# A change to a kernel

A Trainium2 kernel in Tile for eight cores. Each change is traced through the code before it is run; then its result is given, and at the end why.

## The inputs

From the reference program:

~~~python
kernel_name = 'mk_prb_d1_jaxref_r4_fc8c6e'
_drawn_inputs = setup_float32
def setup_float32(seed: int=0):
    np.random.seed(seed)
    _w = jnp.asarray
    def _L0_attn_setup():
        import jax, jax.numpy as jnp
        import numpy as np
        H = 16
        D_IN = 512
        D_H = D_IN // H
        key = jax.random.key(0)
        k1, k2, k3 = jax.random.split(key, 3)
        b, L = (2, 512)
        x = jax.random.normal(k1, (b, L, D_IN), dtype=jnp.float32)
        W_qkv = jax.random.normal(k2, (3 * D_IN, D_IN), dtype=jnp.float32) * D_IN ** (-0.5)
        W_o = jax.random.normal(k3, (D_IN, D_IN), dtype=jnp.float32) * D_IN ** (-0.5)
        return {'x': x, 'W_qkv': W_qkv, 'W_o': W_o}
    _L0_attn_in = _L0_attn_setup()
    def _L0_ffn_setup():
        import jax, jax.numpy as jnp
        import numpy as np
        EPS = 1e-06
        Q_B = 128.0
        def layer_norm(x):
            mean = jnp.mean(x, axis=-1, keepdims=True)
            var = jnp.var(x, axis=-1, keepdims=True)
            return (x - mean) / jnp.sqrt(var + EPS)
        def absmax_quant(x):
            gamma = jnp.max(jnp.abs(x), axis=-1, keepdims=True)
            x_hat = jnp.clip(x * Q_B / gamma, -Q_B + EPS, Q_B - EPS)
            return x_hat * gamma / Q_B
        def ternarize_weights(w):
            gamma = jnp.mean(jnp.abs(w))
            return jnp.sign(jnp.round(w / (gamma + EPS))) * gamma
        def bitlinear(x, w):
            xn = layer_norm(x)
            x_hat = xn + jax.lax.stop_gradient(absmax_quant(xn) - xn)
            w_hat = w + jax.lax.stop_gradient(ternarize_weights(w) - w)
            return jnp.einsum('bsd,od->bso', x_hat, w_hat)
        key = jax.random.key(0)
        k1, k2, k3 = jax.random.split(key, 3)
        B, S, D = (4, 512, 512)
        x = jax.random.normal(k1, (B, S, D), dtype=jnp.float32)
        w_fc = jax.random.normal(k2, (4 * D, D), dtype=jnp.float32) / np.sqrt(D)
        w_proj = jax.random.normal(k3, (D, 4 * D), dtype=jnp.float32) / np.sqrt(4 * D)
        return {'x': x, 'w_fc': w_fc, 'w_proj': w_proj}
    _L0_ffn_in = _L0_ffn_setup()
    _d = {'L0_attn_x': _L0_attn_in['x'], 'L0_attn_W_qkv': _L0_attn_in['W_qkv'], 'L0_attn_W_o': _L0_attn_in['W_o'], 'L0_ffn_w_fc': _L0_ffn_in['w_fc'], 'L0_ffn_w_proj': _L0_ffn_in['w_proj']}
    _x0 = _d['L0_attn_x']
    _d['L0_attn_x'] = jax.random.normal(jax.random.fold_in(jax.random.key(0), 1), (8, 1024, 512), dtype=_x0.dtype)
    del _x0
    return _d
def setup_float32(seed=0):
    import zlib
    import numpy as np
    out = dict(_drawn_inputs(seed))
    spreads = {}
    factors = {}
    for name, (base, spread) in spreads.items():
        noise = np.random.default_rng([zlib.crc32(name.encode()), seed]).standard_normal(out[name].shape)
        drawn = base * np.exp(spread * noise) if base else spread * noise
        out[name] = jnp.asarray(drawn.astype(out[name].dtype))
    for name, factor in factors.items():
        out[name] = (out[name] * factor).astype(out[name].dtype)
    return out
def setup_inputs():
    return {k: jnp.asarray(v).astype(jnp.bfloat16) for k, v in setup_float32(0).items()}
~~~

## The kernel

This version passes the check below.

~~~python
from concourse import bass, mybir
from concourse.masks import make_identity
F32, BF16 = mybir.dt.float32, mybir.dt.bfloat16
AF, ALU, AX = mybir.ActivationFunctionType, mybir.AluOpType, mybir.AxisListType
ET = mybir.EngineType
ALL8 = [list(range(8))]
CORES = ("core_a", "core_b", "hbm")
def input_shard_spec():
    return {
        "L0_attn_x": (CORES, None, None),
        "L0_ffn_w_fc": (CORES, None),
        "L0_ffn_w_proj": (None, CORES),
    }
def kernel(tc, ins, outs):
    nc = tc.nc
    x, wqkv, wo = ins["L0_attn_x"], ins["L0_attn_W_qkv"], ins["L0_attn_W_o"]
    wfc, wproj, out = ins["L0_ffn_w_fc"], ins["L0_ffn_w_proj"], outs[0]
    S32 = 32 ** -0.5
    with (
        tc.sbuf_pool(name="per", bufs=1) as per,
        tc.sbuf_pool(name="ov", bufs=1) as ov,
        tc.sbuf_pool(name="wk", bufs=2) as wk,
        tc.psum_pool(name="ps", bufs=3) as ps,
        tc.psum_pool(name="pm", bufs=1) as pm,
        tc.tile_pool(name="dr", bufs=1, space=bass.MemoryType.DRAM) as dr,
        tc.manual_schedule(engines={ET.PE, ET.Activation, ET.DVE, ET.Pool, ET.SP}),
    ):
        x_sb = per.tile([128, 2, 4, 512], BF16, name="x_sb")
        xnT = per.tile([128, 4, 1024], BF16, name="xnT")
        s2b = per.tile([128, 1024], F32, name="s2b")
        woT = per.tile([128, 4, 512], BF16, name="woT")
        wfcA = per.tile([128, 8, 1024], BF16, name="wfcA")
        wpA = per.tile([128, 8, 1024], BF16, name="wpA")
        KT = per.tile([128, 12 * 342], BF16, name="KT")
        V33 = per.tile([128, 32, 4, 33], BF16, name="V33")
        O = per.tile([128, 8, 512], BF16, name="O")
        ident = per.tile([128, 128], BF16, name="ident")
        ones_b = per.tile([128, 128], BF16, name="ones_b")
        ones_f = per.tile([128, 128], F32, name="ones_f")
        mv = per.tile([128, 8, 2], F32, name="mv")
        r1 = per.tile([128, 8], F32, name="r1")
        nmr1 = per.tile([128, 8], F32, name="nmr1")
        s2 = per.tile([128, 8], F32, name="s2")
        s2p = per.tile([128, 2, 8], BF16, name="s2p")
        tmp8 = per.tile([128, 8], F32, name="tmp8")
        part = per.tile([128, 2], F32, name="part")
        partA = per.tile([128, 8, 2], F32, name="partA")
        psm = per.tile([128, 2], F32, name="psm")
        ngam = per.tile([128, 2], F32, name="ngam")
        thr = per.tile([128, 2], F32, name="thr")
        nthr = per.tile([128, 2], F32, name="nthr")
        eps5 = per.tile([128, 1], F32, name="eps5")
        m2 = per.tile([128, 4, 2], F32, name="m2")
        bq = per.tile([128, 4], F32, name="bq")
        negC = per.tile([128, 4], F32, name="negC")
        blk = per.tile([128, 4], BF16, name="blk")
        eps6 = per.tile([128, 1], F32, name="eps6")
        Rb = per.tile([128, 512], F32, name="Rb")
        off = [0]
        def early(shape, name, at=None):
            n = 2
            for s in shape[1:]:
                n *= s
            if at is not None:
                return ov.tile(shape, BF16, name=name, offset=at)
            t = ov.tile(shape, BF16, name=name, offset=off[0])
            off[0] += (n + 31) // 32 * 32
            return t
        wraw = early([128, 12, 512], "wraw")
        wT = early([128, 4, 1536], "wT")
        QN = early([128, 12 * 342], "QN")
        woraw = early([128, 4, 512], "woraw")
        wfraw = early([128, 2, 512], "wfraw")
        wpraw = early([128, 4, 256], "wpraw")
        wfT = early([128, 4, 256], "wfT")
        wpT = early([128, 2, 512], "wpT")
        wfq = early([128, 1024], "wfq", 8192)
        wpq = early([128, 1024], "wpq", 10240)
        Vc = early([128, 32, 128], "Vc", 0)
        sqs = early([128, 2, 1024], "sq")
        dg = early([128, 8, 128], "dg")
        vsb2 = [early([114, 1536], f"vsb{i}") for i in range(2)]
        xr = x[0].rearrange("(jh p a) d -> jh p a d", jh=2, a=4)
        wr = wqkv.rearrange("(et p) d -> p et d", p=128)
        nc.sync.dma_start(out=x_sb[:, 0, 0:2], in_=xr[0, :, 0:2])
        nc.scalar.dma_start(out=x_sb[:, 0, 2:4], in_=xr[0, :, 2:4])
        nc.sync.dma_start(out=wraw[:, 0:4], in_=wr[:, 0:4])
        nc.scalar.dma_start(out=wraw[:, 4:8], in_=wr[:, 4:8])
        nc.sync.dma_start(out=wraw[:, 8:12], in_=wr[:, 8:12])
        nc.sync.dma_start(out=x_sb[:, 1], in_=xr[1])
        nc.sync.dma_start(out=wfraw[:], in_=wfc.rearrange("(k p) d -> p k d", p=128))
        nc.sync.dma_start(out=wpraw[:], in_=wproj.rearrange("(k p) f -> p k f", p=128))
        nc.sync.dma_start(out=woraw[:], in_=wo.rearrange("(k p) d -> p k d", p=128))
        nc.scalar.preload_act_table_set("natural_log_exp_and_others")
        make_identity(nc, ident[:])
        nc.vector.memset(ones_b[:], 1.0)
        nc.vector.memset(ones_f[:], 1.0)
        nc.vector.memset(eps5[:], 1e-5)
        nc.vector.memset(blk[:], 0.0)
        for b in range(4):
            nc.vector.memset(blk[32 * b : 32 * b + 32, b : b + 1], 1.0)
        nc.vector.memset(eps6[:], 1e-6)
        nc.vector.memset(V33[:, :, :, 32:33], 1.0)
        early_ps = [True]
        mi_n, hold = [0], [False]
        def mi(shape, dt, name):
            if early_ps[0]:
                return ps.tile(shape, dt, name=name, tag="s")
            mi_n[0] += 1
            tag = "mb" if hold[0] or mi_n[0] % 2 else "ma"
            return pm.tile(shape, dt, name=name, tag=tag, bufs=1)
        def mm(o, l, r, st, sp):
            nc.tensor.matmul(o, lhsT=l, rhs=r, start=st, stop=sp)
        def copy(eng, o, i):
            if eng is nc.scalar:
                nc.scalar.activation(o, i, AF.Copy)
            else:
                eng.tensor_copy(o, i)
        xn_tiles = {}
        def ln_half(jh):
            c = slice(4 * jh, 4 * jh + 4)
            for a in range(4):
                st = wk.tile([128, 6], F32, name="bst")
                nc.vector.bn_stats(st[:], x_sb[:, jh, a])
                nc.vector.bn_aggr(mv[:, 4 * jh + a], st[:])
            v = mv[:, c, 1]
            nc.scalar.activation(tmp8[:, c], v, AF.Ln, bias=eps5[:])
            nc.scalar.activation(r1[:, c], tmp8[:, c], AF.Exp, scale=-0.5)
            nc.vector.scalar_tensor_tensor(nmr1[:, c], mv[:, c, 0], -1.0, r1[:, c], ALU.mult, ALU.mult)
            for a in range(4):
                t = 4 * jh + a
                xn = wk.tile([128, 512], BF16, name="xn", bufs=4)
                nc.vector.tensor_scalar(xn[:], x_sb[:, jh, a], r1[:, t : t + 1], nmr1[:, t : t + 1], ALU.mult, ALU.add)
                xn_tiles[jh, a] = xn
        def ln2():
            nc.vector.tensor_tensor(s2[:], r1[:], r1[:], ALU.mult)
            nc.vector.tensor_tensor(s2[:], s2[:], mv[:, :, 1], ALU.mult)
            nc.scalar.activation(s2[:], s2[:], AF.Ln, bias=eps6[:])
            nc.scalar.activation(s2[:], s2[:], AF.Exp, scale=-0.5)
            nc.vector.tensor_copy(s2p[:, 0], s2[:])
            nc.vector.tensor_tensor(s2p[:, 1], s2[:], s2p[:, 0], ALU.subtract)
        def s2bc(jh):
            p = mi([128, 4, 128], F32, "pmb")
            for i in range(2):
                d = dg[:, 4 * i : 4 * i + 4]
                nc.vector.tensor_tensor(d, ident[:].unsqueeze(1).to_broadcast([128, 4, 128]),
                                        s2p[:, i, 4 * jh : 4 * jh + 4].unsqueeze(2).to_broadcast([128, 4, 128]), ALU.mult)
                mm(p[:], ones_b[:], d, i == 0, i == 1)
            nc.vector.tensor_copy(s2b[:].rearrange("q (jh p a) -> q jh a p", jh=2, a=4)[:, jh], p[:])
        def xT(jh, a0, dst, engs, pool=None):
            p = mi([128, 2, 4, 128], BF16, "pmt")
            for i in range(2):
                for dc in range(4):
                    nc.tensor.transpose(p[:, i, dc], xn_tiles[jh, a0 + i][:, dc * 128 : dc * 128 + 128], ident[:])
            d = dst[:].rearrange("q dc (jh p a) -> q jh a dc p", jh=2, a=4)
            for i in range(2):
                copy(engs[i], d[:, jh, a0 + i], p[:, i])
        def wtrans(et0, eng):
            p = mi([128, 2, 4, 128], BF16, "pmw")
            for i in range(2):
                for dc in range(4):
                    nc.tensor.transpose(p[:, i, dc], wraw[:, et0 + i, dc * 128 : dc * 128 + 128], ident[:])
            copy(eng, wT[:].rearrange("q dc (et e) -> q et dc e", e=128)[:, et0 : et0 + 2], p[:])
        bounds = [0, 86, 171, 257, 342]
        qk_eng = [0]
        def qkproj(ch, et0, engs):
            t0, t1 = bounds[ch], bounds[ch + 1]
            n = t1 - t0
            p = mi([128, 2, 2, 86], F32, "pmq")
            for qk in range(2):
                for e in range(2):
                    for dc in range(4):
                        b = 341 * qk
                        mm(p[:, qk, e, :n], wT[:, dc, (et0 + e) * 128 : (et0 + e) * 128 + 128],
                           xnT[:, dc, b + t0 : b + t1], dc == 0, dc == 3)
            for qk, dst in ((0, QN), (1, KT)):
                d = dst[:].rearrange("q (t e) -> q e t", e=12)[:, et0 : et0 + 2, t0:t1]
                copy(engs[qk], d, p[:, qk, :, :n])
        def norms(ch):
            sq = sqs
            q, k = QN[:, 1024 * ch : 1024 * ch + 1024], KT[:, 4 + 1024 * ch : 1028 + 1024 * ch]
            nc.vector.tensor_tensor(sq[:, 0], q, q, ALU.mult)
            nc.vector.tensor_tensor(sq[:, 1], k, k, ALU.mult)
            p = mi([128, 2, 8, 4], F32, "pmn")
            for i in range(2):
                for t in range(8):
                    mm(p[:, i, t], sq[:, i, 128 * t : 128 * t + 128], blk[:], True, True)
            nm = wk.tile([128, 2], F32, name="nm", bufs=1)
            nc.vector.tensor_reduce(nm[:], p[:].rearrange("p i t b -> p i (t b)"), AX.X, ALU.max)
            dq = wk.tile([128, 2, 128], BF16, name="dq", bufs=1)
            for i in range(2):
                nc.vector.tensor_scalar(dq[:, i], ident[:], nm[:, i : i + 1], None, ALU.mult)
            p = mi([128, 2, 128], F32, "pmd")
            mm(p[:], ones_b[:], dq[:], True, True)
            nc.vector.tensor_reduce(m2[:, ch], p[:], AX.X, ALU.max)
            e = bq[:, ch : ch + 1]
            nc.vector.tensor_scalar(e, m2[:, ch, 0:1], m2[:, ch, 1:2], 1e-30, ALU.mult, ALU.add)
            nc.scalar.activation(e, e, AF.Ln)
            nc.scalar.activation(e, e, AF.Exp, scale=0.5)
            nc.vector.tensor_scalar(e, e, -1.02 * S32, 70.0, ALU.mult, ALU.add)
            nc.vector.tensor_scalar(negC[:, ch : ch + 1], e, 0.0, None, ALU.min)
        qd = {}
        QR = {}
        def qstore(ch):
            t = dr.tile([128, 1024], BF16, name=f"qd{ch}")
            nc.sync.dma_start(out=t[:], in_=QN[:, 1024 * ch : 1024 * ch + 1024])
            qd[ch] = t
        def qload(ch, qc):
            t = per.tile([128, 2, 1024], BF16, name="QR", bufs=4)
            src = qd[ch][:].rearrange("(a d) j -> d a j", a=4)
            for rg in range(4):
                nc.sync.dma_start(out=t[32 * rg : 32 * rg + 32], in_=src[:, 2 * qc : 2 * qc + 2])
            QR[ch, qc] = t
        vd = dr.tile([342, 1536], BF16, name="vd")
        vsbs = {}
        def vproj(vt, ec):
            if ec == 0:
                vsbs[vt] = vsb2[vt % 2]
            p = mi([114, 512], F32, "pmv")
            tk = 682 + 114 * vt
            for dc in range(4):
                mm(p[:], xnT[:, dc, tk : tk + 114], wT[:, dc, ec * 512 : ec * 512 + 512], dc == 0, dc == 3)
            nc.vector.tensor_copy(vsbs[vt][:, ec * 512 : ec * 512 + 512], p[:])
            if ec == 2:
                nc.sync.dma_start(out=vd[114 * vt : 114 * vt + 114], in_=vsbs[vt][:])
                h0, h1 = ((0, 10), (10, 20), (20, 32))[vt]
                vf = vd[:].flatten()[1024 : 1024 + 16384 * 32].rearrange("(hh p e) -> p hh e", p=128, e=128)
                nc.sync.dma_start(out=Vc[:, h0:h1], in_=vf[:, h0:h1])
                nc.gpsimd.tensor_copy(V33[:, h0:h1, :, 0:32], Vc[:, h0:h1].rearrange("q h (b d) -> q h b d", b=4))
        Pt = {}
        def step(segs):
            P = per.tile([128, 4, 512], BF16, name="P", bufs=6)
            w = 512 // len(segs)
            h0 = segs[0][1]
            for pair in range(2):
                s = ps.tile([128, 2, 512], F32, name="s", tag="s")
                for n, (c, h, half) in enumerate(segs):
                    q = QR[h // 4, min(c, 1)]
                    jq = 256 * (h % 4) + (128 if c == 3 else 0)
                    j = 4 + 256 * h + 128 * half
                    for i in range(2):
                        b = 2 * pair + i
                        sl = slice(32 * b, 32 * b + 32)
                        rhs = q[sl, :, jq : jq + 256] if c == 0 else q[sl, (0, 0, 1, 1)[c], jq : jq + w]
                        mm(s[:, i, n * w : n * w + w], KT[sl, j : j + 128], rhs, True, True)
                nc.scalar.activation(P[:, 2 * pair : 2 * pair + 2], s[:], AF.Exp, scale=S32, bias=negC[:, h0 // 4 : h0 // 4 + 1])
            for n, (c, h, half) in enumerate(segs):
                Pt[c, h, half] = (P, n * w, w)
        tiles_of = {0: (0, 1, 2, 3), 1: (4, 5), 2: (6,), 3: (7,)}
        def pv(c, hs):
            ts = tiles_of[c]
            p = mi([128, 4, 33], F32, "pmo")
            n = 0
            for h in hs:
                for i in range(len(ts)):
                    for half in range(2):
                        P, o, w = Pt[c, h, half]
                        for b in range(4):
                            mm(p[:, n], P[:, b, o + 128 * i : o + 128 * i + 128], V33[:, 2 * h + half, b],
                               half == 0 and b == 0, half == 1 and b == 3)
                    n += 1
            rl = wk.tile([128, 4, 1], F32, name="rl")
            nc.vector.reciprocal(rl[:, :n], p[:, :n, 32:33])
            if len(hs) == 1:
                o, q, l = O[:, ts[0] : ts[0] + n, 32 * hs[0] : 32 * hs[0] + 32], p[:, :n, 0:32], rl[:, :n]
            else:
                o = O[:, ts[0], 32 * hs[0] : 32 * hs[0] + 32 * n].rearrange("q (h d) -> q h d", h=n)
                q, l = p[:, :n, 0:32], rl[:, :n]
            nc.vector.tensor_tensor(o, q, l.to_broadcast([128, n, 32]), ALU.mult)
        hT = None
        def ffn1(ft, t2):
            r, k = ft // 2, ft % 2
            p = mi([128, 512], F32, "pmf")
            for dc in range(4):
                mm(p[:], wfcA[:, r, dc * 256 + 128 * k : dc * 256 + 128 * k + 128], xnT[:, dc, 512 * t2 : 512 * t2 + 512], dc == 0, dc == 3)
            nc.vector.tensor_tensor(hT[:, ft, 512 * t2 : 512 * t2 + 512], p[:], s2b[:, 512 * t2 : 512 * t2 + 512], ALU.mult)
        AA, VV = (nc.scalar, nc.scalar), (nc.vector, nc.vector)
        ln_half(0)
        for i in range(4):
            wtrans(2 * i, nc.scalar)
        xT(0, 0, xnT, VV)
        xT(0, 2, xnT, VV)
        for i in range(4, 6):
            wtrans(2 * i, nc.scalar)
        for i in range(6):
            qkproj(0, 2 * i, AA)
        ln_half(1)
        qstore(0)
        qload(0, 0)
        xT(1, 0, xnT, AA)
        xT(1, 2, xnT, AA)
        nc.vector.tensor_reduce(part[:, 0:1], wfraw[:], AX.XY, ALU.add, apply_absolute_value=True)
        nc.vector.tensor_reduce(part[:, 1:2], wpraw[:], AX.XY, ALU.add, apply_absolute_value=True)
        def g_exchange():
            with tc.collective(replica_groups=ALL8, shared_outs=[partA[:]], sems=1) as cc:
                (rv,) = cc.sems
                inc = cc.remote_dma_broadcast_einops(partA[:], part[:], remote_sem=rv, repeat="R p f -> S p R f")
                cc.wait_inc(rv, inc, acquire=[partA[:]])
        g_exchange()
        norms(0)
        def fc_trans():
            p = mi([128, 4, 2, 128], BF16, "pmx")
            for k in range(2):
                for dc in range(4):
                    nc.tensor.transpose(p[:, dc, k], wfraw[:, k, dc * 128 : dc * 128 + 128], ident[:])
            nc.vector.tensor_copy(wfT[:].rearrange("q dc (k f) -> q dc k f", k=2), p[:])
            p = mi([128, 2, 4, 128], BF16, "pmy")
            for k in range(2):
                for oc in range(4):
                    nc.tensor.transpose(p[:, k, oc], wpraw[:, oc, k * 128 : k * 128 + 128], ident[:])
            nc.vector.tensor_copy(wpT[:].rearrange("q k (oc o) -> q k oc o", oc=4), p[:])
        for ec in range(3):
            vproj(0, ec)
        def gamma():
            nc.vector.tensor_reduce(psm[:], partA[:].rearrange("p r f -> p f r"), AX.X, ALU.add)
            p = mi([128, 2], F32, "pmg")
            mm(p[:], ones_f[:], psm[:], True, True)
            nc.vector.tensor_scalar(ngam[:], p[:], -(2.0 ** -20), None, ALU.mult)
            nc.vector.tensor_scalar(thr[:], ngam[:], -0.5, 0.5e-6, ALU.mult, ALU.add)
            nc.vector.tensor_scalar(nthr[:], thr[:], -1.0, None, ALU.mult)
            for i, (raw, q, dst) in enumerate(((wfT, wfq, wfcA), (wpT, wpq, wpA))):
                flat = raw[:].rearrange("q a b -> q (a b)")
                pos = wk.tile([128, 1024], BF16, name="pos", bufs=1)
                nc.vector.tensor_scalar(pos[:], flat, thr[:, i : i + 1], None, ALU.is_gt)
                nc.vector.scalar_tensor_tensor(q[:], flat, nthr[:, i : i + 1], pos[:], ALU.is_lt, ALU.subtract)
                with tc.collective(replica_groups=ALL8, shared_outs=[dst[:]], sems=1) as cc:
                    (rv,) = cc.sems
                    inc = cc.remote_dma_broadcast_einops(dst[:], q[:], remote_sem=rv, repeat="R p f -> S p R f")
                    cc.wait_inc(rv, inc, acquire=[dst[:]])
        def wo_trans():
            for k0 in range(0, 4, 2):
                p = mi([128, 2, 4, 128], BF16, "pmz")
                for i in range(2):
                    for dc in range(4):
                        nc.tensor.transpose(p[:, i, dc], woraw[:, k0 + i, dc * 128 : dc * 128 + 128], ident[:])
                nc.vector.tensor_copy(woT[:].rearrange("q dc (k e) -> q k dc e", k=4)[:, k0 : k0 + 2], p[:])
        early_ps[0] = False
        fills = []
        F = lambda c, f: fills.append((c, f))
        F(900, fc_trans)
        F(100, gamma)
        for ch in range(1, 4):
            for i in range(6):
                F(750, lambda ch=ch, i=i: qkproj(ch, 2 * i, (VV, VV)[i % 2]))
            F(500, lambda ch=ch: (norms(ch), qstore(ch), qload(ch, 0)))
            if ch < 3:
                for ec in range(3):
                    F(1050, lambda ch=ch, ec=ec: vproj(ch, ec))
        F(100, ln2)
        for jh in range(2):
            F(600, lambda jh=jh: s2bc(jh))
        def start_late():
            nonlocal hT
            hT = ov.tile([128, 16, 1024], BF16, name="hT", offset=0)
        F(0, start_late)
        for t2 in range(2):
            for ft in range(16):
                F(1050, lambda ft=ft, t2=t2: ffn1(ft, t2))
        done = [0.0]
        def run_fill(target):
            while fills and done[0] < target:
                c, f = fills.pop(0)
                done[0] += c
                f()
        stepsA = [[(0, h, half)] for h in range(16) for half in range(2)]
        stepsB = [[(1, h, 0), (1, h, 1)] for h in range(16)]
        for c in (2, 3):
            stepsB += [[(c, h + i, half) for i in range(2) for half in range(2)] for h in range(0, 16, 2)]
        pend = []
        def after(segs):
            hs = [h for c, h, half in segs if half == 1]
            if hs:
                pend.append((segs[0][0], hs))
        gel = [False]
        def gelu():
            gel[0] = True
            for jh in range(2):
                for g in range(4):
                    v = hT[:, 4 * g : 4 * g + 4, 512 * jh : 512 * jh + 512]
                    nc.scalar.activation(v, v, AF.Gelu, scale=ngam[:, 0:1])
            nc.scalar.preload_act_table_set("natural_log_exp_and_others")
        st_sb = per.tile([128, 8, 2], F32, name="st_sb")
        sc = per.tile([128, 8], F32, name="sc")
        nmu = per.tile([128, 8], F32, name="nmu")
        def late_tiles():
            nonlocal t2b, h2s, hs2, ob, evs
            t2b = ov.tile([128, 8, 512], BF16, name="t2b", offset=32768)
            hs2 = ov.tile([128, 8, 512], BF16, name="hs2", offset=40960)
            ob = [ov.tile([128, 512], BF16, name=f"ob{i}", offset=49152 + 1024 * i) for i in range(2)]
            h2s = ov.tile([128, 16, 512], BF16, name="h2", offset=51200)
        def ev_tiles():
            nonlocal evs
            evs = [ov.tile([128, 8, 512], BF16, name=f"ev{i}", offset=51200 + 8192 * i) for i in range(2)]
        t2b = h2s = hs2 = ob = evs = None
        def h_tok(ft, jh, a):
            return hT[:, ft, 512 * jh + a : 512 * jh + 512 : 4]
        def fold(jh, k):
            v = hT[:, :, 512 * jh : 512 * jh + 512]
            A = nc.vector.tensor_tensor
            if k < 4:
                A(h2s[:, 4 * k : 4 * k + 4], v[:, 4 * k : 4 * k + 4], v[:, 4 * k : 4 * k + 4], ALU.mult)
            elif k < 6:
                g = 4 * (k - 4)
                A(h2s[:, g : g + 4], h2s[:, g : g + 4], h2s[:, 8 + g : 12 + g], ALU.add)
                A(hs2[:, g : g + 4], v[:, g : g + 4], v[:, 8 + g : 12 + g], ALU.add)
            else:
                A(h2s[:, 0:4], h2s[:, 0:4], h2s[:, 4:8], ALU.add)
                A(hs2[:, 0:4], hs2[:, 0:4], hs2[:, 4:8], ALU.add)
        def stats(jh):
            p = mi([128, 4, 2], F32, "pms")
            for a in range(4):
                for i, src in enumerate((hs2, h2s)):
                    for g in range(4):
                        mm(p[:, a, i : i + 1], src[:, g, a:512:4], ones_b[:, 0:1], g == 0, g == 3)
            nc.vector.tensor_scalar(st_sb[:, 4 * jh : 4 * jh + 4], p[:], 1.0 / 2048, None, ALU.mult)
        def stats_fin2(jh):
            c = slice(4 * jh, 4 * jh + 4)
            mu, ms = st_sb[:, c, 0], st_sb[:, c, 1]
            t = tmp8[:, c]
            nc.vector.tensor_scalar(nmu[:, c], mu, -1.0, None, ALU.mult)
            nc.vector.tensor_tensor(t, mu, mu, ALU.mult)
            nc.vector.tensor_tensor(t, ms, t, ALU.subtract)
            nc.vector.tensor_scalar(t, t, 0.0, None, ALU.max)
            nc.scalar.activation(t, t, AF.Ln, bias=eps6[:])
            nc.scalar.activation(sc[:, c], t, AF.Exp, scale=-0.5)
            nc.vector.tensor_scalar(sc[:, c], sc[:, c], ngam[:, 1:2], None, ALU.mult)
        def rsum():
            rs = hs2[:, 0]
            with nc.allow_low_precision(reason="sums of 16 values in -1, 0, 1"):
                nc.vector.tensor_reduce(rs, wpA[:].rearrange("q r (k o) -> q o (r k)", k=2), AX.X, ALU.add)
            p = mi([128, 512], F32, "pmr")
            mm(p[:], ones_b[:], rs, True, True)
            nc.vector.tensor_copy(Rb[:], p[:])
        yp = {}
        ysb = {}
        def ffn2(t, part_):
            a, jh = t // 2, t % 2
            if part_ == 0:
                yp[t] = pm.tile([128, 512], F32, name="yp", tag="ma", bufs=1)
                hold[0] = True
            p = yp[t]
            for ft in range(4 * part_, 4 * part_ + 4):
                mm(p[:], h_tok(ft, jh, a), wpA[:, ft // 2, (ft % 2) * 512 : (ft % 2) * 512 + 512], ft == 0, ft == 15)
            if part_ == 3:
                hold[0] = False
                c = 4 * jh + a
                u = wk.tile([128, 512], F32, name="u", bufs=4)
                nc.vector.tensor_copy(u[:], p[:])
                yp[t] = u
        def comb(t):
            a, jh = t // 2, t % 2
            c, u = 4 * jh + a, yp[t]
            nc.vector.scalar_tensor_tensor(u[:], Rb[:], nmu[:, c : c + 1], u[:], ALU.mult, ALU.add)
            nc.vector.scalar_tensor_tensor(t2b[:, t], u[:], sc[:, c : c + 1], x_sb[:, jh, a], ALU.mult, ALU.add)
        oTs = {}
        def otrans(t, d0, d1):
            p = mi([128, 4, 128], BF16, "pmot")
            for dc in range(d0, d1):
                nc.tensor.transpose(p[:, dc], O[:, t, dc * 128 : dc * 128 + 128], ident[:])
            oT = wk.tile([128, 4, 128], BF16, name="oT", bufs=3)
            nc.vector.tensor_copy(oT[:, d0:d1], p[:, d0:d1])
            oTs[t] = oT
        def oproj(t, d0, d1):
            a, jh = t // 2, t % 2
            oT = oTs[t]
            q = mi([128, 512], F32, "pmop")
            for dc in range(d0, d1):
                mm(q[:], oT[:, dc], woT[:, dc], dc == d0, dc == d1 - 1)
            if d1 < 4:
                nc.vector.tensor_tensor(t2b[:, t], q[:], t2b[:, t], ALU.add)
                return
            ob_ = ob[t % 2]
            nc.vector.tensor_tensor(ob_[:], q[:], t2b[:, t], ALU.add)
            ev = evs[t % 2]
            with tc.collective(replica_groups=ALL8, shared_outs=[ev[:]], sems=1) as cc:
                (rv,) = cc.sems
                inc = cc.remote_dma_broadcast_einops(ev[:], ob_[:], remote_sem=rv, repeat="R p f -> S p R f")
                cc.wait_inc(rv, inc, acquire=[ev[:]])
            o = out.rearrange("r (jh p a) d -> a jh p r d", jh=2, a=4)
            nc.sync.dma_start(out=o[a, jh], in_=ev[:])
        def OP(t, d0=0, d1=4):
            F(100 * (d1 - d0), lambda: otrans(t, d0, d1))
            F(262 * (d1 - d0), lambda: oproj(t, d0, d1))
        F(0, gelu)
        F(900, wo_trans)
        F(0, late_tiles)
        F(300, rsum)
        k = 0
        for jh in range(2):
            for a in range(4):
                t = 2 * a + jh
                for pt in range(4):
                    F(1050, lambda t=t, pt=pt: ffn2(t, pt))
                    k = 4 * a + pt
                    if 2 <= k <= 8:
                        F(0, lambda jh=jh, k=k: fold(jh, k - 2))
                if a == 2:
                    F(900, lambda jh=jh: stats(jh))
                    F(0, lambda jh=jh: stats_fin2(jh))
                    for t in range(3):
                        F(0, lambda jh=jh, t=t: comb(2 * t + jh))
                if a == 3:
                    F(0, lambda jh=jh: comb(6 + jh))
        F(0, ev_tiles)
        for t in range(4):
            OP(t)
        GEL = 13000
        tot = sum(c for c, _ in fills)
        rate = (tot + 3000 - GEL) / 62
        done[0] = 0.0
        steps = stepsA + stepsB
        for i, segs in enumerate(steps):
            c, h = segs[0][:2]
            while (h // 4, min(c, 1)) not in QR:
                if c:
                    qload(h // 4, 1)
                else:
                    cc, f = fills.pop(0)
                    done[0] += cc
                    f()
            g0 = gel[0]
            step(segs)
            run_fill(rate * (i + 0.5) + GEL * g0)
            while pend:
                pv(*pend.pop(0))
            after(segs)
            run_fill(rate * (i + 1) + GEL * g0)
            if i == 32 + 17:
                for t in (4, 5):
                    OP(t)
            if i == 32 + 25:
                OP(6)
            if i == 32 + 30:
                OP(7, 0, 3)
        run_fill(1e18)
        while pend:
            pv(*pend.pop(0))
        OP(7, 3, 4)
        run_fill(1e18)
~~~

## The check

Each version is built for the chip and then run in the instruction-level simulator with its race detector on. The run must end, and the outputs must be finite and agree with the reference within bounds. A version can fail by a data race, a semaphore race, a deadlock, NaN or inf, wrong values, a read of memory that it has not written, or a refusal by the build. The simulator fills memory that was never written with NaN and refuses most reads of bytes that still belong to an earlier tile. Tile gives a tile its slot at its first write; tiles of one tag take their slots in the order in which the code first writes them, while other ready work may be reordered; a deadlock over slots is found when the kernel is built.

## Change 1, to the kernel above

~~~diff
--- before.py
+++ after.py
@@ -1,5 +1,8 @@
+from contextlib import ExitStack
 from concourse import bass, mybir
+from concourse.libnrt import get_dma_mask_from_physical
 from concourse.masks import make_identity
+from concourse.replica_groups import CoreAddress, logical_to_physical_core_id
 F32, BF16 = mybir.dt.float32, mybir.dt.bfloat16
 AF, ALU, AX = mybir.ActivationFunctionType, mybir.AluOpType, mybir.AxisListType
 ET = mybir.EngineType
@@ -11,12 +14,19 @@
         "L0_ffn_w_fc": (CORES, None),
         "L0_ffn_w_proj": (None, CORES),
     }
+def route(arm, src, dst):
+    base = arm.logical - arm.logical % 8
+    s = logical_to_physical_core_id(base + src, arm.node_id_4)
+    d = logical_to_physical_core_id(base + dst, arm.node_id_4)
+    a = CoreAddress.from_physical(d)
+    return a.pnc, a.rid, get_dma_mask_from_physical(s, d)
 def kernel(tc, ins, outs):
     nc = tc.nc
     x, wqkv, wo = ins["L0_attn_x"], ins["L0_attn_W_qkv"], ins["L0_attn_W_o"]
     wfc, wproj, out = ins["L0_ffn_w_fc"], ins["L0_ffn_w_proj"], outs[0]
     S32 = 32 ** -0.5
     with (
+        ExitStack() as stack,
         tc.sbuf_pool(name="per", bufs=1) as per,
         tc.sbuf_pool(name="ov", bufs=1) as ov,
         tc.sbuf_pool(name="wk", bufs=2) as wk,
@@ -117,7 +127,7 @@
             else:
                 eng.tensor_copy(o, i)
         xn_tiles = {}
-        def ln_half(jh):
+        def ln_half(jh, eng):
             c = slice(4 * jh, 4 * jh + 4)
             for a in range(4):
                 st = wk.tile([128, 6], F32, name="bst")
@@ -130,7 +140,7 @@
             for a in range(4):
                 t = 4 * jh + a
                 xn = wk.tile([128, 512], BF16, name="xn", bufs=4)
-                nc.vector.tensor_scalar(xn[:], x_sb[:, jh, a], r1[:, t : t + 1], nmr1[:, t : t + 1], ALU.mult, ALU.add)
+                eng.tensor_scalar(xn[:], x_sb[:, jh, a], r1[:, t : t + 1], nmr1[:, t : t + 1], ALU.mult, ALU.add)
                 xn_tiles[jh, a] = xn
         def ln2():
             nc.vector.tensor_tensor(s2[:], r1[:], r1[:], ALU.mult)
@@ -178,27 +188,33 @@
                 copy(engs[qk], d, p[:, qk, :, :n])
         def norms(ch):
             sq = sqs
-            q, k = QN[:, 1024 * ch : 1024 * ch + 1024], KT[:, 4 + 1024 * ch : 1028 + 1024 * ch]
-            nc.vector.tensor_tensor(sq[:, 0], q, q, ALU.mult)
-            nc.vector.tensor_tensor(sq[:, 1], k, k, ALU.mult)
-            p = mi([128, 2, 8, 4], F32, "pmn")
-            for i in range(2):
-                for t in range(8):
-                    mm(p[:, i, t], sq[:, i, 128 * t : 128 * t + 128], blk[:], True, True)
             nm = wk.tile([128, 2], F32, name="nm", bufs=1)
-            nc.vector.tensor_reduce(nm[:], p[:].rearrange("p i t b -> p i (t b)"), AX.X, ALU.max)
             dq = wk.tile([128, 2, 128], BF16, name="dq", bufs=1)
-            for i in range(2):
-                nc.vector.tensor_scalar(dq[:, i], ident[:], nm[:, i : i + 1], None, ALU.mult)
-            p = mi([128, 2, 128], F32, "pmd")
-            mm(p[:], ones_b[:], dq[:], True, True)
-            nc.vector.tensor_reduce(m2[:, ch], p[:], AX.X, ALU.max)
-            e = bq[:, ch : ch + 1]
-            nc.vector.tensor_scalar(e, m2[:, ch, 0:1], m2[:, ch, 1:2], 1e-30, ALU.mult, ALU.add)
-            nc.scalar.activation(e, e, AF.Ln)
-            nc.scalar.activation(e, e, AF.Exp, scale=0.5)
-            nc.vector.tensor_scalar(e, e, -1.02 * S32, 70.0, ALU.mult, ALU.add)
-            nc.vector.tensor_scalar(negC[:, ch : ch + 1], e, 0.0, None, ALU.min)
+            def n1():
+                q, k = QN[:, 1024 * ch : 1024 * ch + 1024], KT[:, 4 + 1024 * ch : 1028 + 1024 * ch]
+                nc.vector.tensor_tensor(sq[:, 0], q, q, ALU.mult)
+                nc.vector.tensor_tensor(sq[:, 1], k, k, ALU.mult)
+            def n2():
+                p = mi([128, 2, 8, 4], F32, "pmn")
+                for i in range(2):
+                    for t in range(8):
+                        mm(p[:, i, t], sq[:, i, 128 * t : 128 * t + 128], blk[:], True, True)
+                nc.vector.tensor_reduce(nm[:], p[:].rearrange("p i t b -> p i (t b)"), AX.X, ALU.max)
+                for i in range(2):
+                    nc.vector.tensor_scalar(dq[:, i], ident[:], nm[:, i : i + 1], None, ALU.mult)
+            def n3():
+                p = mi([128, 2, 128], F32, "pmd")
+                mm(p[:], ones_b[:], dq[:], True, True)
+                nc.vector.tensor_reduce(m2[:, ch], p[:], AX.X, ALU.max)
+                e = bq[:, ch : ch + 1]
+                nc.vector.tensor_scalar(e, m2[:, ch, 0:1], m2[:, ch, 1:2], 1e-30, ALU.mult, ALU.add)
+                nc.scalar.activation(e, e, AF.Ln)
+                nc.scalar.activation(e, e, AF.Exp, scale=0.5)
+                nc.vector.tensor_scalar(e, e, -1.02 * S32, 70.0, ALU.mult, ALU.add)
+                nc.vector.tensor_scalar(negC[:, ch : ch + 1], e, 0.0, None, ALU.min)
+                ready.add(ch)
+            return n1, n2, n3
+        ready = set()
         qd = {}
         QR = {}
         def qstore(ch):
@@ -275,7 +291,7 @@
                 mm(p[:], wfcA[:, r, dc * 256 + 128 * k : dc * 256 + 128 * k + 128], xnT[:, dc, 512 * t2 : 512 * t2 + 512], dc == 0, dc == 3)
             nc.vector.tensor_tensor(hT[:, ft, 512 * t2 : 512 * t2 + 512], p[:], s2b[:, 512 * t2 : 512 * t2 + 512], ALU.mult)
         AA, VV = (nc.scalar, nc.scalar), (nc.vector, nc.vector)
-        ln_half(0)
+        ln_half(0, nc.vector)
         for i in range(4):
             wtrans(2 * i, nc.scalar)
         xT(0, 0, xnT, VV)
@@ -284,11 +300,15 @@
             wtrans(2 * i, nc.scalar)
         for i in range(6):
             qkproj(0, 2 * i, AA)
-        ln_half(1)
         qstore(0)
         qload(0, 0)
+        n1, n2, n3 = norms(0)
+        n1()
+        ln_half(1, nc.gpsimd)
+        n2()
         xT(1, 0, xnT, AA)
         xT(1, 2, xnT, AA)
+        n3()
         nc.vector.tensor_reduce(part[:, 0:1], wfraw[:], AX.XY, ALU.add, apply_absolute_value=True)
         nc.vector.tensor_reduce(part[:, 1:2], wpraw[:], AX.XY, ALU.add, apply_absolute_value=True)
         def g_exchange():
@@ -297,7 +317,6 @@
                 inc = cc.remote_dma_broadcast_einops(partA[:], part[:], remote_sem=rv, repeat="R p f -> S p R f")
                 cc.wait_inc(rv, inc, acquire=[partA[:]])
         g_exchange()
-        norms(0)
         def fc_trans():
             p = mi([128, 4, 2, 128], BF16, "pmx")
             for k in range(2):
@@ -309,8 +328,6 @@
                 for oc in range(4):
                     nc.tensor.transpose(p[:, k, oc], wpraw[:, oc, k * 128 : k * 128 + 128], ident[:])
             nc.vector.tensor_copy(wpT[:].rearrange("q k (oc o) -> q k oc o", oc=4), p[:])
-        for ec in range(3):
-            vproj(0, ec)
         def gamma():
             nc.vector.tensor_reduce(psm[:], partA[:].rearrange("p r f -> p f r"), AX.X, ALU.add)
             p = mi([128, 2], F32, "pmg")
@@ -318,15 +335,16 @@
             nc.vector.tensor_scalar(ngam[:], p[:], -(2.0 ** -20), None, ALU.mult)
             nc.vector.tensor_scalar(thr[:], ngam[:], -0.5, 0.5e-6, ALU.mult, ALU.add)
             nc.vector.tensor_scalar(nthr[:], thr[:], -1.0, None, ALU.mult)
-            for i, (raw, q, dst) in enumerate(((wfT, wfq, wfcA), (wpT, wpq, wpA))):
-                flat = raw[:].rearrange("q a b -> q (a b)")
-                pos = wk.tile([128, 1024], BF16, name="pos", bufs=1)
-                nc.vector.tensor_scalar(pos[:], flat, thr[:, i : i + 1], None, ALU.is_gt)
-                nc.vector.scalar_tensor_tensor(q[:], flat, nthr[:, i : i + 1], pos[:], ALU.is_lt, ALU.subtract)
-                with tc.collective(replica_groups=ALL8, shared_outs=[dst[:]], sems=1) as cc:
-                    (rv,) = cc.sems
-                    inc = cc.remote_dma_broadcast_einops(dst[:], q[:], remote_sem=rv, repeat="R p f -> S p R f")
-                    cc.wait_inc(rv, inc, acquire=[dst[:]])
+        def ternary(i):
+            raw, q, dst = ((wfT, wfq, wfcA), (wpT, wpq, wpA))[i]
+            flat = raw[:].rearrange("q a b -> q (a b)")
+            pos = wk.tile([128, 1024], BF16, name="pos", bufs=1)
+            nc.vector.tensor_scalar(pos[:], flat, thr[:, i : i + 1], None, ALU.is_gt)
+            nc.vector.scalar_tensor_tensor(q[:], flat, nthr[:, i : i + 1], pos[:], ALU.is_lt, ALU.subtract)
+            with tc.collective(replica_groups=ALL8, shared_outs=[dst[:]], sems=1) as cc:
+                (rv,) = cc.sems
+                inc = cc.remote_dma_broadcast_einops(dst[:], q[:], remote_sem=rv, repeat="R p f -> S p R f")
+                cc.wait_inc(rv, inc, acquire=[dst[:]])
         def wo_trans():
             for k0 in range(0, 4, 2):
                 p = mi([128, 2, 4, 128], BF16, "pmz")
@@ -337,22 +355,39 @@
         early_ps[0] = False
         fills = []
         F = lambda c, f: fills.append((c, f))
+        for ec in range(3):
+            F(1050, lambda ec=ec: vproj(0, ec))
         F(900, fc_trans)
+        F(750, lambda: qkproj(1, 0, VV))
+        F(750, lambda: qkproj(1, 2, VV))
         F(100, gamma)
+        F(750, lambda: qkproj(1, 4, VV))
+        F(0, lambda: ternary(0))
+        F(750, lambda: qkproj(1, 6, VV))
+        F(750, lambda: qkproj(1, 8, VV))
+        F(750, lambda: qkproj(1, 10, VV))
         for ch in range(1, 4):
-            for i in range(6):
-                F(750, lambda ch=ch, i=i: qkproj(ch, 2 * i, (VV, VV)[i % 2]))
-            F(500, lambda ch=ch: (norms(ch), qstore(ch), qload(ch, 0)))
-            if ch < 3:
-                for ec in range(3):
-                    F(1050, lambda ch=ch, ec=ec: vproj(ch, ec))
-        F(100, ln2)
-        for jh in range(2):
-            F(600, lambda jh=jh: s2bc(jh))
+            if ch > 1:
+                for i in range(6):
+                    F(750, lambda ch=ch, i=i: qkproj(ch, 2 * i, VV))
+            n1, n2, n3 = norms(ch)
+            F(0, lambda ch=ch, n1=n1: (qstore(ch), qload(ch, 0), n1()))
+            rest = [(1050, lambda ch=ch, ec=ec: vproj(ch, ec)) for ec in range(3)] if ch < 3 else \
+                [(100, ln2), (600, lambda: s2bc(0)), (600, lambda: s2bc(1))]
+            F(*rest[0])
+            if ch == 1:
+                F(0, lambda: ternary(1))
+            F(400, n2)
+            F(*rest[1])
+            F(100, n3)
+            F(*rest[2])
+        F(900, wo_trans)
         def start_late():
             nonlocal hT
             hT = ov.tile([128, 16, 1024], BF16, name="hT", offset=0)
         F(0, start_late)
+        F(0, lambda: late_tiles())
+        F(0, lambda: rsum1())
         for t2 in range(2):
             for ft in range(16):
                 F(1050, lambda ft=ft, t2=t2: ffn1(ft, t2))
@@ -383,26 +418,23 @@
         sc = per.tile([128, 8], F32, name="sc")
         nmu = per.tile([128, 8], F32, name="nmu")
         def late_tiles():
-            nonlocal t2b, h2s, hs2, ob, evs
+            nonlocal t2b, h2s, hs2, ob
             t2b = ov.tile([128, 8, 512], BF16, name="t2b", offset=32768)
             hs2 = ov.tile([128, 8, 512], BF16, name="hs2", offset=40960)
             ob = [ov.tile([128, 512], BF16, name=f"ob{i}", offset=49152 + 1024 * i) for i in range(2)]
             h2s = ov.tile([128, 16, 512], BF16, name="h2", offset=51200)
-        def ev_tiles():
-            nonlocal evs
-            evs = [ov.tile([128, 8, 512], BF16, name=f"ev{i}", offset=51200 + 8192 * i) for i in range(2)]
-        t2b = h2s = hs2 = ob = evs = None
+        t2b = h2s = hs2 = ob = None
         def h_tok(ft, jh, a):
             return hT[:, ft, 512 * jh + a : 512 * jh + 512 : 4]
         def fold(jh, k):
             v = hT[:, :, 512 * jh : 512 * jh + 512]
             A = nc.vector.tensor_tensor
-            if k < 4:
-                A(h2s[:, 4 * k : 4 * k + 4], v[:, 4 * k : 4 * k + 4], v[:, 4 * k : 4 * k + 4], ALU.mult)
-            elif k < 6:
-                g = 4 * (k - 4)
-                A(h2s[:, g : g + 4], h2s[:, g : g + 4], h2s[:, 8 + g : 12 + g], ALU.add)
-                A(hs2[:, g : g + 4], v[:, g : g + 4], v[:, 8 + g : 12 + g], ALU.add)
+            if k < 8:
+                A(h2s[:, 2 * k : 2 * k + 2], v[:, 2 * k : 2 * k + 2], v[:, 2 * k : 2 * k + 2], ALU.mult)
+            elif k < 12:
+                g = 2 * (k - 8)
+                A(h2s[:, g : g + 2], h2s[:, g : g + 2], h2s[:, 8 + g : 10 + g], ALU.add)
+                A(hs2[:, g : g + 2], v[:, g : g + 2], v[:, 8 + g : 10 + g], ALU.add)
             else:
                 A(h2s[:, 0:4], h2s[:, 0:4], h2s[:, 4:8], ALU.add)
                 A(hs2[:, 0:4], hs2[:, 0:4], hs2[:, 4:8], ALU.add)
@@ -424,12 +456,15 @@
             nc.scalar.activation(t, t, AF.Ln, bias=eps6[:])
             nc.scalar.activation(sc[:, c], t, AF.Exp, scale=-0.5)
             nc.vector.tensor_scalar(sc[:, c], sc[:, c], ngam[:, 1:2], None, ALU.mult)
-        def rsum():
-            rs = hs2[:, 0]
-            with nc.allow_low_precision(reason="sums of 16 values in -1, 0, 1"):
-                nc.vector.tensor_reduce(rs, wpA[:].rearrange("q r (k o) -> q o (r k)", k=2), AX.X, ALU.add)
+        def rsum1():
+            v = wpA[:].rearrange("q r (k o) -> q (r k) o", k=2)
+            w = hs2[:]
+            nc.gpsimd.tensor_tensor(w, v[:, 0:8], v[:, 8:16], ALU.add)
+            for n in (4, 2, 1):
+                nc.gpsimd.tensor_tensor(w[:, 0:n], w[:, 0:n], w[:, n : 2 * n], ALU.add)
+        def rsum2():
             p = mi([128, 512], F32, "pmr")
-            mm(p[:], ones_b[:], rs, True, True)
+            mm(p[:], ones_b[:], hs2[:, 0], True, True)
             nc.vector.tensor_copy(Rb[:], p[:])
         yp = {}
         ysb = {}
@@ -471,39 +506,57 @@
                 return
             ob_ = ob[t % 2]
             nc.vector.tensor_tensor(ob_[:], q[:], t2b[:, t], ALU.add)
-            ev = evs[t % 2]
-            with tc.collective(replica_groups=ALL8, shared_outs=[ev[:]], sems=1) as cc:
-                (rv,) = cc.sems
-                inc = cc.remote_dma_broadcast_einops(ev[:], ob_[:], remote_sem=rv, repeat="R p f -> S p R f")
-                cc.wait_inc(rv, inc, acquire=[ev[:]])
-            o = out.rearrange("r (jh p a) d -> a jh p r d", jh=2, a=4)
-            nc.sync.dma_start(out=o[a, jh], in_=ev[:])
+            rv = col.sems[t]
+            for arm in tc.SwitchCoreId([ET.Pool, ET.SP], n=128):
+                me = arm.logical % 8
+                pnc, rid, mask = route(arm, me, 0)
+                col.remote_dma(gd[t, me], ob_[:], remote_sem=rv, pid=pnc, routing_id=rid, dma_engine_mask=mask)
+                if me == 0:
+                    n = sum(bin(route(arm, q, 0)[2]).count("1") for q in range(8))
+                    col.wait_inc(rv, n, acquire=[gd[t]])
+                    nc.sync.dma_start(out=o_t[a, jh], in_=gd[t])
+        gd = nc.dram_tensor("gath", [8, 8, 128, 512], BF16)
+        o_t = out.rearrange("r (jh p a) d -> a jh r p d", jh=2, a=4)
+        col = None
+        def open_gather():
+            nonlocal col
+            col = stack.enter_context(tc.collective(replica_groups=ALL8, shared_outs=[gd[:]], sems=8))
         def OP(t, d0=0, d1=4):
             F(100 * (d1 - d0), lambda: otrans(t, d0, d1))
             F(262 * (d1 - d0), lambda: oproj(t, d0, d1))
+        F(300, rsum2)
         F(0, gelu)
-        F(900, wo_trans)
-        F(0, late_tiles)
-        F(300, rsum)
-        k = 0
-        for jh in range(2):
-            for a in range(4):
-                t = 2 * a + jh
-                for pt in range(4):
-                    F(1050, lambda t=t, pt=pt: ffn2(t, pt))
-                    k = 4 * a + pt
-                    if 2 <= k <= 8:
-                        F(0, lambda jh=jh, k=k: fold(jh, k - 2))
-                if a == 2:
-                    F(900, lambda jh=jh: stats(jh))
-                    F(0, lambda jh=jh: stats_fin2(jh))
-                    for t in range(3):
-                        F(0, lambda jh=jh, t=t: comb(2 * t + jh))
-                if a == 3:
-                    F(0, lambda jh=jh: comb(6 + jh))
-        F(0, ev_tiles)
-        for t in range(4):
-            OP(t)
+        done_c, stats_done = set(), set()
+        order = [(0, 0), (1, 0), (0, 1), (1, 1), (2, 0), (2, 1), (3, 0), (3, 1)]
+        folds = [(jh, k) for jh in range(2) for k in range(13)]
+        for a, jh in order:
+            t = 2 * a + jh
+            for pt in range(4):
+                F(1050, lambda t=t, pt=pt: ffn2(t, pt))
+                if (a, jh) != (0, 0):
+                    for _ in range(3):
+                        if folds:
+                            F(0, lambda f=folds.pop(0): fold(*f))
+                            if not folds or folds[0][1] == 0:
+                                j = 1 if not folds else 0
+                                F(300, lambda j=j: (stats(j), stats_fin2(j)))
+                                for b in range(2):
+                                    late = (b, j)
+                                    if order.index(late) <= order.index((a, jh)) and not (late == (a, jh) and pt < 3):
+                                        F(0, lambda l=late: comb(2 * l[0] + l[1]))
+                                        done_c.add(late)
+                                stats_done.add(j)
+            for l in order[: order.index((a, jh)) + 1]:
+                if l not in done_c and l[1] in stats_done:
+                    F(0, lambda l=l: comb(2 * l[0] + l[1]))
+                    done_c.add(l)
+            if (a, jh) == (2, 0):
+                F(0, open_gather)
+                OP(0)
+                OP(1)
+            if (a, jh) == (2, 1):
+                OP(2)
+                OP(3)
         GEL = 13000
         tot = sum(c for c, _ in fills)
         rate = (tot + 3000 - GEL) / 62
@@ -511,7 +564,7 @@
         steps = stepsA + stepsB
         for i, segs in enumerate(steps):
             c, h = segs[0][:2]
-            while (h // 4, min(c, 1)) not in QR:
+            while (h // 4, min(c, 1)) not in QR or h // 4 not in ready:
                 if c:
                     qload(h // 4, 1)
                 else:
@@ -521,7 +574,7 @@
             g0 = gel[0]
             step(segs)
             run_fill(rate * (i + 0.5) + GEL * g0)
-            while pend:
+            while pend and i >= 5:
                 pv(*pend.pop(0))
             after(segs)
             run_fill(rate * (i + 1) + GEL * g0)
@@ -537,3 +590,4 @@
             pv(*pend.pop(0))
         OP(7, 3, 4)
         run_fill(1e18)
+        stack.close()
~~~

### Trace

1. Hunks in order.
- Imports, and `route`, which returns a physical core, a routing id and a DMA mask.
- `ExitStack` entered first in the `with`.
- `ln_half(jh, eng)`: xn is written by `eng`.
- `norms` split into `n1, n2, n3`, plus a `ready` set; nm and dq (`bufs=1`) are named at the `norms(ch)` call.
- Prologue reordered; `ln_half(1, nc.gpsimd)`; `vproj(0)` leaves the prologue for fills.
- `gamma` loses its loop to `ternary(i)`; fills are reordered; `wo_trans`, `late_tiles` and `rsum1` move before ffn1.
- `ev_tiles` removed; `fold` now has 13 parts.
- `rsum` becomes `rsum1` on GpSimd plus `rsum2` on PE and DVE.
- `oproj` ends in a gather to core 0 through DRAM `gd`, with eight semaphores in `col`.
- ffn2 order changed to `order`; OP(0..3) come earlier.
- The step loop gains a `ready` test and `pend and i >= 5`; `stack.close()` ends it.

2. Prologue. `n1()` reads QN[0:1024] and KT[4:1028]. qkproj(0) wrote t 0..85, that is 86*12 = 1032 elements, so both reads are covered. qkproj(0) reads K tokens 341..426, inside half 0. `n2` and `n3` run with `early_ps` true, so their PSUM tiles carry tag "s" (3 slots of 2 banks), and each tile is consumed before the next is needed. xn has 4 slots, and the xT(0) transposes read the first four before `ln_half(1)` reuses them. The GpSimd operands are x_sb, r1 and nmr1, all in SBUF; the Trainium skill's PSUM page bars GpSimd only from PSUM. `n3()` ends with `ready.add(0)`, before step 0.

3. nm and dq for ch 1, 2 and 3 are named while fills are built, with one slot per tag. Does that deadlock? The slot is taken at first write. The order is n2(1), n3(1), n2(2), n3(2), n2(3), n3(3), and n3 is dq's last reader. Each slot frees before the next first write. `sqs` is likewise written by n1(ch) only after n2(ch-1).

4. V33 timing. Total cost: 3150 + 900 + 4500 + 100 + 9000 + 9100 (ch rests) + 900 + 33600 + 300 + 33600 + 600 + 5792 = 101542. The rate is (101542 - 10000)/62 ≈ 1476.
- At i=0, target 738 pops vproj(0,0) and target 1476 pops vproj(0,1). At i=1, target 2214 pops vproj(0,2).
- The first `pv` is at i=5, so hh 0..9 are written.
- h=5 needs vproj(1,2), done by 12300; its pv falls at i=12, after target 18456.
- h=10 needs vproj(2,2), done by 20450; its pv is at i=22, target about 33200.
All V33 reads follow their writes.

5. P slots. Steps 0..5 first-write six P tiles, exactly `bufs=6`. At i=5, after the step, pend holds h=0 and h=1 and both are consumed. Step 6 takes P0's slot, whose reader pv(0,[0]) is already in program order. No cycle forms at the sixth tile.

6. Readiness of later chunks. At i=8, h//4 = 1. Cost before n3(1) is 8650+1050+400+1050 = 11150, below 8*1476 = 11808, so n3(1) has been popped; otherwise the while loop pops fills. For c>=1 all four chunks are ready, so the `qload` branch cannot spin.

7. Offsets in `ov`, in bytes: wraw 0, wT 12288, QN 24576, woraw 32800, wfraw 36896, wpraw 38944, wfT 40992, wpT 43040, sq 45088, dg 49184, vsb 51232..57376.
- `late_tiles` now runs before ffn1. t2b 32768..40960 covers QN's tail, woraw, wfraw and part of wpraw. `wo_trans` is listed before it, and n1(3) and fc_trans are earlier.
- hs2 40960..49152 covers wfT, wpT and sq. ternary(1) and n2(3) precede it.
- ob covers dg, last read by s2bc(1), which is `rest[2]` of ch 3, before `start_late`.
- hT 0..32768 covers wT, Vc, wfq and wpq, whose readers are all earlier fills.
No early tile is read after being overlaid.

8. `rsum1`: v is [128,16,512] and w = v[0:8]+v[8:16], followed by folds of 4, 2 and 1. These are integers of magnitude at most 16, exact in bf16. wpA comes from ternary(1)'s collective, earlier. The GPSIMD page warns that the cores are not ordered against each other across instructions, but each core here reads only partitions it wrote, and Tile adds the waits. hs2[:,0] is read by `rsum2`, queued before any fold; hs2 is first rewritten at fold k=8, and Tile orders that write after the matmul.

9. `fold`: k 0..7 square pairs 0..15. k 8..11 have g = 0, 2, 4, 6 and pair with 8+g. k=12 folds 4..7 into 0..3, which `stats` reads. Twenty-six entries are popped three per part, starting at block (1,0).
- After 12, block (0,1) part 0 pops (0,12). Then folds[0] is (1,0), so stats(0) is queued before fold(1,0) rewrites h2s. comb(0) and comb(2) follow; u for both exists.
- The last two pop at (1,1) part 0: stats(1), comb(1), with (1,1) skipped because pt<3. comb(3) is queued at block end.
- Blocks from (2,0) on comb at their own end.
The u slots: u0 and u1 are freed before u2 and u3, and four exist. All eight combs are present.

10. Does the stats tile collide with yp? yp holds "ma" and `hold[0]` is True between parts, so `mi` gives "mb". OP runs after part 3, with hold False and yp copied into u. No PSUM slot cycle appears.

11. OP(0) now follows block (2,0), at cost about 83150. With GEL that is i ≈ 47. O tiles 0..3 finish with pv(0,[15]) at i=32. OP(0) also needs comb(0), and OP(1) needs comb(1), both queued earlier. OP(4) and OP(5) are appended at i=49, after c=1's last pv at i=48. OP(3) needs comb(3), also earlier.

12. The gather. ob_ [128,512] goes to gd[t, me] [128,512], distinct for each t and core. gd[t] is [8,128,512] and o_t[a,jh] is r, p, d = [8,128,512], so the shapes agree. One semaphore per t, used once, so no wait mixes rounds. Core 0 waits for the sum over q of the mask popcounts; the DMA page says a completion climbs by one per participating engine, and only the full count means landed data. Partial arrivals cannot meet that total. `acquire=[gd[t]]` stands before the SP output DMA.

13. Can the gather hang? Only core 0 waits for the arrivals. Each sender's DMA depends on its own work plus the collective's opening. The earlier collectives are closed when `open_gather` runs, and it precedes OP(0) in the list. Core 0 issues its own send before its wait. SP's earlier loads do not depend on that wait. `stack.close()` runs while the pools are open. No cycle is visible.

14. Is ob[t%2] rewritten at t+2 before its send has been read? Tile tracks accesses to ob_; the inside of `remote_dma` is not printed. Nor is it printed whether the check reads every core's `out`: only core 0 writes it, where before all eight did. Both stay open, and the second would show as unwritten output.

15. Weighing: slots, fill order, overlays, shapes and counts all close. The riskiest new access is the SP read of gd[t], closed by `col.wait_inc(rv, n, acquire=[gd[t]])` with n summed over all senders. The residual doubts are core-0-only output and the unseen helper internals. The forecast is a pass.

Verdict before the run: it passes the check (chance of passing: 70 in 100).

### Result

The version passed the check.

## Why change 1 passed

A near version failed with a data race:

~~~text
concourse.bass_interp.WorkerRaceCondition: Worker process crashed during simulation: 1 (exit code 1), 2 (exit code 1), 3 (exit code 1), 4 (exit code 1), 5 (exit code 1), 6 (exit code 1), 7 (exit code 1), 8 (exit code 1)
Worker 4 raised bass_rust.RaceCondition: Single-core race (core 3)
READ(hs2_2518) without proper synchronization with prior op WRITE(hs2_1594) which is Pool instruction #15, but this READ is only synchronized with Pool instructions through #14.
[cut]
~~~

From that version to this one:

~~~diff
--- before.py
+++ after.py
@@ -525,7 +525,4 @@
             F(100 * (d1 - d0), lambda: otrans(t, d0, d1))
             F(262 * (d1 - d0), lambda: oproj(t, d0, d1))
-        F(0, gelu)
-        F(900, wo_trans)
-        F(0, late_tiles)
         F(300, rsum2)
         F(0, gelu)
~~~

The place most easily broken is the hand-over from `rsum1` to `rsum2`. `rsum1` leaves its Pool sums in `hs2[:]`, and `rsum2` reads `hs2[:, 0]` much later through the nonlocal name `hs2`, which `late_tiles` binds. Both must see one tile. In this version `F(0, lambda: late_tiles())` is queued once, just before `F(0, lambda: rsum1())`, and nothing rebinds the name before `F(300, rsum2)`. The matmul therefore reads the tile that Pool wrote, and Tile has a write to order it behind.

The near version kept the old block `F(0, gelu)`, `F(900, wo_trans)`, `F(0, late_tiles)` in front of `rsum2`. Its second `late_tiles` made another `hs2` at offset 40960, a tile that `rsum1` had not written. The message matches: `READ(hs2_2518)` against `WRITE(hs2_1594)`, two names for the same bytes, with the reader synchronised only through Pool #14 while the write is #15. #15 is likely an add of `rsum1`, and the reader likely the `rsum2` matmul. The rule, that a read is ordered behind the writes of its own tile and, where that tile has no write yet, not behind those of an earlier tile at the same address, comes from the message and the code together. The old block would also have run `gelu` twice over hT; that result was not run. A simulator pass settles nothing about the chip.

The trace in hindsight. The forecast was right. Steps 7 and 8 decided it: they place `late_tiles` before ffn1, after the readers of the tiles it covers, and `rsum2` before any fold. Neither asks whether `hs2` still names the same tile when `rsum2` runs, and step 15 ranks the gather as the riskiest access.

Step 9's "u0 and u1 are freed before u2 and u3" holds only if u is counted by block, while its combs are numbered by t. By t, the blocks run 0, 2, 1, 3, so `comb(0)` and `comb(2)` free u0 and u2 before u1 and u3 are written; four slots still suffice.

Step 14 left open the unprinted inside of `remote_dma` and whether the check reads every core's `out`. The result settles, in the simulator, that reuse of `ob` is ordered and that output written by core 0 alone is accepted.

To carry over. When a change moves the call that allocates overlaid tiles ahead of a new producer, check that the old call is gone, so that no rebinding of the name falls between the producer and its reader.
